# A change to a kernel

A Trainium2 kernel in raw Bass. Each change is traced through the code before it is run; then its result is given, and at the end why.

## The reference

~~~python
import numpy as np
import jax
import jax.numpy as jnp
def _softmax(x, axis=-1):
    return jax.nn.softmax(x, axis=axis)
def _gelu(x):
    return jax.nn.gelu(x, approximate=True)
def _silu(x):
    return jax.nn.silu(x)
def _sigmoid(x):
    return jax.nn.sigmoid(x)
def _layernorm(x, axis=-1, eps=1e-05):
    m = jnp.mean(x, axis=axis, keepdims=True)
    v = jnp.var(x, axis=axis, keepdims=True)
    return (x - m) / jnp.sqrt(v + eps)
def _scatter_add(tgt, idx, src, axis=0):
    return tgt.at[idx].add(src)
def _segment_sum(src, seg, n):
    return jax.ops.segment_sum(src, seg, n)
kernel_name = 'mk_adj_preln_d1_adj_r2_8a8af9'
def setup_inputs(seed: int=0):
    np.random.seed(seed)
    _w = jnp.asarray
    def _rec_inputs():
        import jax
        import jax.numpy as jnp
        _gk = jax.random.key(seed)
        x = -0.000929 + 1 * jax.random.normal(jax.random.fold_in(_gk, 1), (4096, 128), jnp.float32)
        _w = (1.0 + jnp.arange(4096, dtype=jnp.float32)) ** (-0.5)
        _w = _w / _w.mean()
        _pij = jnp.clip(0.00390625 * _w[:, None] * _w[None, :], 0.0, 1.0)
        _a = jax.random.uniform(jax.random.fold_in(_gk, 2), (4096, 4096)) < _pij
        _af = _a.astype(jnp.float32)
        _af = _af * jax.random.uniform(jax.random.fold_in(_gk, 3), (4096, 4096), jnp.float32, 0.05, 1)
        adj = _af
        return (x, adj)
    x, adj = _rec_inputs()
    def _L0_gnn_setup():
        import jax, jax.numpy as jnp
        import numpy as np
        N = 4096
        F_IN = 128
        F_OUT = 128
        ALPHA = 0.2
        NEG_INF = -9000000000000000.0
        def _signed_adj(key, n, p=0.002):
            r = jax.random.uniform(key, (n, n), dtype=jnp.float32)
            return jnp.where(r < p, 1.0, jnp.where(r > 1.0 - p, -1.0, 0.0)).astype(jnp.float32)
        key = jax.random.key(seed)
        k_h, k_na, k_ea, k_w, k_a = jax.random.split(key, 5)
        h = jax.random.normal(k_h, (N, F_IN), dtype=jnp.float32)
        node_adj = _signed_adj(k_na, N)
        edge_adj = _signed_adj(k_ea, N)
        lim_w = 1.414 * np.sqrt(6.0 / (F_IN + F_OUT))
        W = jax.random.uniform(k_w, (F_IN, F_OUT), dtype=jnp.float32, minval=-lim_w, maxval=lim_w)
        lim_a = 1.414 * np.sqrt(6.0 / (2 * F_OUT + 1))
        a = jax.random.uniform(k_a, (2 * F_OUT, 1), dtype=jnp.float32, minval=-lim_a, maxval=lim_a)
        return {'h': h, 'node_adj': node_adj, 'edge_adj': edge_adj, 'W': W, 'a': a}
    _L0_gnn_all = _L0_gnn_setup()
    _L0_gnn_in = {k: v for k, v in _L0_gnn_all.items() if k in ('W', 'a')}
    del _L0_gnn_all
    return {'x': x, 'adj': adj, 'L0_gnn_W': _L0_gnn_in['W'], 'L0_gnn_a': _L0_gnn_in['a']}
def reference(x, adj, L0_gnn_W, L0_gnn_a):
    import jax
    import jax.numpy as jnp
    def _L0_gnn_ref(h, node_adj, edge_adj, W, a):
        import jax, jax.numpy as jnp
        import numpy as np
        N = 4096
        F_IN = 128
        F_OUT = 128
        ALPHA = 0.2
        NEG_INF = -9000000000000000.0
        def _signed_adj(key, n, p=0.002):
            r = jax.random.uniform(key, (n, n), dtype=jnp.float32)
            return jnp.where(r < p, 1.0, jnp.where(r > 1.0 - p, -1.0, 0.0)).astype(jnp.float32)
        hw = h @ W
        pos = (node_adj > 0).astype(hw.dtype)
        neg = (node_adj < 0).astype(hw.dtype)
        h_plus = pos @ hw
        h_minus = neg @ hw
        a1, a2 = (a[:F_OUT], a[F_OUT:])
        e_plus = jax.nn.leaky_relu((h_plus @ a1 + h_minus @ a2)[:, 0], ALPHA)
        e_minus = jax.nn.leaky_relu((h_minus @ a1 + h_plus @ a2)[:, 0], ALPHA)
        scores = jnp.where(edge_adj > 0, e_plus[None, :], NEG_INF)
        scores = jnp.where(edge_adj < 0, e_minus[None, :], scores)
        attn = jax.nn.softmax(scores, axis=1)
        h_prime = attn * edge_adj @ hw
        return h_prime
    h = jnp.maximum(_layernorm(x, axis=-1), 0.0)
    x = x + _L0_gnn_ref(h, adj, adj, L0_gnn_W, L0_gnn_a)
    return x
_drawn_inputs = setup_inputs
def setup_inputs(seed=0):
    import zlib
    import numpy as np
    out = dict(_drawn_inputs(seed))
    spreads = {}
    factors = {}
    for name, (base, spread) in spreads.items():
        noise = np.random.default_rng([zlib.crc32(name.encode()), seed]).standard_normal(out[name].shape)
        drawn = base * np.exp(spread * noise) if base else spread * noise
        out[name] = jnp.asarray(drawn.astype(out[name].dtype))
    for name, factor in factors.items():
        out[name] = (out[name] * factor).astype(out[name].dtype)
    return out
~~~

## The kernel

This version passes the check below.

~~~python
import numpy as np
import concourse.bass as bass
from concourse import mybir
from contextlib import ExitStack
P = 128
FP32 = mybir.dt.float32
FP32R = mybir.dt.float32r
BF16 = mybir.dt.bfloat16
INT32 = mybir.dt.int32
ALU = mybir.AluOpType
ACT = mybir.ActivationFunctionType
AX = mybir.AxisListType
EPS = 1e-5
ALPHA = 0.2
Z_LOW, Z_HIGH = 1e-18, 1e30
SCORE_HIGH = 70.0
QT, CB = 4, 2
LOADED, MASKS, EVACUATED = 12, 4, 4
TRANSPOSED_BANKS, PRODUCT_BANK, SUMS_BANK = 4, 4, 6
POST_AFTER, F_AFTER, G_AFTER, OUTPUT_AFTER = 3, 5, 7, 8
MORE_AFTER = {2: (0, 0, 4), 4: (0, 4, 8)}
AHEAD, MASK_AHEAD = 3, 4
EARLY_MASKED, EARLY_TRANSPOSED, EARLY_EVACUATED = 8, 6, 4
F_COLS, U_COLS, ONE_COL, N_COLS = slice(0, 3), slice(3, 6), 6, 7
MASKED, PRODUCT, OUTPUT = "masked", "product", "output"
SCORES, MORE, FINAL = "scores", "more", "final"
class Item:
    def __init__(self, kind, visit, columns=None, pos=None):
        self.kind, self.visit, self.columns, self.pos = kind, visit, columns, pos
class Visit:
    def __init__(self, number, kind, q, known, columns):
        self.number, self.kind, self.q = number, kind, q
        if kind == SCORES:
            newest = max(known - 1, 0)
            masked = [Item(MASKED, self, c) for c in range(known, columns)]
            old = [Item(PRODUCT, self, c) for c in range(newest)]
            places = [(k / len(masked), it) for k, it in enumerate(masked)]
            places += [((k + 0.5) / len(old), it) for k, it in enumerate(old)]
            self.items = [it for _, it in sorted(places, key=lambda e: e[0])]
            self.items += [Item(PRODUCT, self, c) for c in range(newest, known)]
        else:
            self.items = [Item(PRODUCT, self, c) for c in range(known, columns)]
        for pos, it in enumerate(self.items):
            it.pos = pos
        self.chunks = len(self.items)
        self.sums_bank = SUMS_BANK + number % 2
        products = [it for it in self.items if it.kind == PRODUCT]
        self.first_product, self.last_product = (products[0], products[-1]) if products else (None, None)
def schedule(T):
    quads, per_quad, columns = T // QT, QT // CB, T // CB
    visits = []
    reached = [q * per_quad for q in range(quads)]
    for q in range(quads):
        visits.append(Visit(len(visits), SCORES, q, reached[q], columns))
        if q in MORE_AFTER:
            row, first, last = MORE_AFTER[q]
            assert first == reached[row] and last <= q * per_quad
            visits.append(Visit(len(visits), MORE, row, first, last))
            reached[row] = last
    for q in [0, 7, 1, 6, 2, 5, 3, 4]:
        visits.append(Visit(len(visits), FINAL, q, reached[q], columns))
    items, outputs, chunks = [], [], 0
    for visit in visits:
        for it in visit.items:
            items.append(it)
            chunks += 1
            if outputs and chunks == outputs[0][0]:
                items.append(Item(OUTPUT, outputs.pop(0)[1]))
        visit.chunks_done = chunks
        if visit.kind == FINAL:
            outputs.append((chunks + OUTPUT_AFTER, visit))
    items += [Item(OUTPUT, visit) for _, visit in outputs]
    chunk = mask = product = evacuated = outputs_done = 0
    for n, it in enumerate(items):
        it.n, it.chunk, it.mask, it.product, it.evacuated = n, chunk, mask, product, evacuated
        if it.kind == OUTPUT:
            it.number = outputs_done
            outputs_done += 1
        chunk += it.kind != OUTPUT
        mask += it.kind == MASKED
        product += it.kind == PRODUCT
        evacuated += it.kind != MASKED
    posts, fs, gs = {}, {}, {}
    for visit in visits:
        visit.n = visit.items[-1].n
        posts.setdefault(min(visit.n + POST_AFTER, len(items) - 2), []).append(visit)
        if visit.kind == SCORES:
            fs[visit.n + F_AFTER] = visit
            gs[visit.n + G_AFTER] = visit
        visit.adds = any(v.q == visit.q and v.first_product for v in visits[:visit.number])
    last_user = [None] * 6
    turn = 0
    for it in items:
        width = 2 if it.kind == PRODUCT else 1
        before = visits[it.visit.number - 1]
        free = it.visit.kind == SCORES and not (before.kind == MORE and it.n <= before.n + POST_AFTER + AHEAD + 1)
        starts = range(TRANSPOSED_BANKS + free + 1 - width)
        if it.n < EARLY_TRANSPOSED:
            starts = (0, 2)
        elif width == 1:
            starts = sorted(starts, key=lambda b: abs(b - 2))
        def since(b):
            return max([last_user[k].n for k in range(b, b + width) if last_user[k]] + [it.n - AHEAD - 1])
        it.bank = min(starts, key=since)
        it.users_before = {last_user[k] for k in range(it.bank, it.bank + width)} - {None}
        for k in range(it.bank, it.bank + width):
            last_user[k] = it
        if it is it.visit.first_product:
            it.visit.product_bank = PRODUCT_BANK + {SCORES: 1, MORE: 0, FINAL: turn % 2}[it.visit.kind]
            turn += it.visit.kind == FINAL
            it.visit.user_before = last_user[it.visit.product_bank]
            last_user[it.visit.product_bank] = it.visit
    return visits, items, posts, fs, gs
def shared_tensors(nc, ctx, T, F):
    def sb(name, shape, dt=FP32):
        return ctx.enter_context(nc.sbuf_tensor(name, shape, dt))
    class S:
        x_sb = sb("x_sb", [P, T, F])
        hw = sb("hw", [P, T, F])
        uv = sb("uv", [P, T, 2])
        ident = sb("ident", [P, P])
        ones = sb("ones", [P, P])
        flag = sb("flag", [P, 1], INT32)
    return S
def main_path(nc, S, x, adj, W, a, out):
    N, F = x.shape
    T = N // P
    CW = CB * P
    QW = QT * P
    CHUNK = CB * QW
    GRP = 4
    NG = T // GRP
    XG = 8
    visits, items, posts, fs, gs = schedule(T)
    chunks = [it for it in items if it.kind != OUTPUT]
    x_rows = x.rearrange("(t p) f -> p t f", p=P)
    out_rows = out.rearrange("(t p) f -> p t f", p=P)
    adj_rows = adj.rearrange("(t p) n -> p t n", p=P)
    x_sb, hw, uv, ident, ones = S.x_sb, S.hw, S.uv, S.ident, S.ones
    with ExitStack() as ctx:
        def sb(name, shape, dt=FP32):
            return ctx.enter_context(nc.sbuf_tensor(name, shape, dt))
        def sem(name):
            return ctx.enter_context(nc.semaphore(name))
        W_aug = sb("W_aug", [P, F + 2])
        W_T = sb("W_T", [P, F])
        a_sb = sb("a_sb", [P, 2])
        stats = sb("stats", [P, T, 6])
        mv = sb("mv", [P, T, 2])
        var_eps = sb("var_eps", [P, T])
        std = sb("std", [P, T])
        rstd0 = sb("rstd0", [P, T])
        newton = sb("newton", [P, T])
        rstd = sb("rstd", [P, T])
        mean_rstd = sb("mean_rstd", [P, T])
        hT = sb("hT", [P, 2, GRP * P])
        u_rest = sb("u_rest", [P, 2, T])
        ident_bf = sb("ident_bf", [P, P], BF16)
        loaded_rows = sb("loaded_rows", [P, LOADED, CHUNK])
        row_mask = sb("row_mask", [P, MASKS, CHUNK], BF16)
        high = sb("high", [P, EVACUATED, CHUNK], FP32R)
        low = sb("low", [P, EVACUATED, CHUNK], FP32R)
        mask = sb("mask", [P, EVACUATED, CHUNK], BF16)
        unused = sb("unused", [P, 2, CHUNK], BF16)
        G_high = sb("G_high", [P, T, F], FP32R)
        G_low = sb("G_low", [P, T, F], FP32R)
        cols = sb("cols", [P, T, N_COLS + 1], BF16)
        G_quad = sb("G_quad", [P, QT, F])
        f_quad = sb("f_quad", [P, QT])
        f_rest = sb("f_rest", [P, 2, QT])
        f_parts = sb("f_parts", [P, QT, 3], BF16)
        product_T = sb("product_T", [P, T * P])
        xn = product_T[:, :].rearrange("p (t f) -> p t f", f=F)
        out_rows_sb = sb("out_rows_sb", [P, 2, QT, F])
        sums = sb("sums", [P, T, N_COLS + 1])
        e_plus = sb("e_plus", [P, T])
        Z = sb("Z", [P, T])
        Z_held = sb("Z_held", [P, T])
        Z_inverse = sb("Z_inverse", [P, T])
        small = sb("small", [P, QT])
        least = sb("least", [P, T // QT * T // CB])
        first_max = sb("first_max", [P, 1])
        shift = sb("shift", [P, 1])
        scores = sb("scores", [P, QT])
        check = sb("check", [P, 4, T])
        verdict = sb("verdict", [P, 4])
        ps = ctx.enter_context(nc.psum_tensor("ps", [P, 8, 512], FP32))
        x_loaded = [sem(f"x_loaded{g}") for g in range(T // XG)]
        w_loaded = sem("w_loaded")
        ident_zero = sem("ident_zero")
        const_ready = sem("const_ready")
        wT_done = sem("wT_done")
        wT_copied = sem("wT_copied")
        wa_done = sem("wa_done")
        wa_copied = sem("wa_copied")
        var_ready = sem("var_ready")
        std_ready = sem("std_ready")
        norm_ready = sem("norm_ready")
        xn_ready = [sem(f"xn_ready{g}") for g in range(NG)]
        hT_done = sem("hT_done")
        hT_copied = sem("hT_copied")
        hw_done = sem("hw_done")
        hw_copied = sem("hw_copied")
        u_ready = sem("u_ready")
        dve_step = sem("dve_step")
        pool_step = sem("pool_step")
        chunk_loaded = [sem(f"chunk_loaded{s}") for s in range(LOADED)]
        row_masked = sem("row_masked")
        transposed = sem("transposed")
        first_read = sem("first_read")
        act_masked = sem("act_masked")
        checked = sem("checked")
        evacuated = sem("evacuated")
        multiplied = sem("multiplied")
        visit_posted = sem("visit_posted")
        first_max_ready = sem("first_max_ready")
        shift_ready = sem("shift_ready")
        scores_ready = sem("scores_ready")
        f_ready = sem("f_ready")
        G_high_ready = sem("G_high_ready")
        G_quad_ready = sem("G_quad_ready")
        cols_ready = sem("cols_ready")
        G_ready = sem("G_ready")
        row_bad = sem("row_bad")
        inverse_ready = sem("inverse_ready")
        out_transposed = sem("out_transposed")
        out_ready = sem("out_ready")
        all_bad = sem("all_bad")
        stored = [sem(f"stored{s}") for s in range(2)]
        NORM_DVE, NORM_ACT, NORM_POOL = (0, 2), (1, 3, 4), (5, 6, 7)
        FREE_QUAD = 1
        block = ctx.enter_context(nc.Block())
        @block.sync
        def _(sp):
            for k in range(T // XG):
                sp.dma_start(x_sb[:, k * XG:(k + 1) * XG, :],
                             x_rows[:, k * XG:(k + 1) * XG, :]).then_inc(x_loaded[k], 16)
            def store(it):
                sp.wait_ge(out_ready, it.number + 1)
                rows = slice(it.visit.q * QT, (it.visit.q + 1) * QT)
                sp.dma_start(out_rows[:, rows, :], out_rows_sb[:, it.number % 2, :, :])\
                    .then_inc(stored[it.number % 2], 16)
            outputs = [it for it in items if it.kind == OUTPUT]
            for it in chunks:
                s = it.chunk % LOADED
                while it.chunk >= LOADED and outputs and outputs[0].n < chunks[it.chunk - LOADED].n:
                    store(outputs.pop(0))
                if it.chunk >= LOADED:
                    last = chunks[it.chunk - LOADED]
                    if last.kind == MASKED:
                        sp.wait_ge(row_masked, last.mask + 1)
                    else:
                        sp.wait_ge(transposed, last.n + 1)
                sp.dma_start(loaded_rows[:, s, :].rearrange("p (t n) -> p t n", t=QT),
                             adj_rows[:, it.visit.q * QT:(it.visit.q + 1) * QT,
                                      it.columns * CW:(it.columns + 1) * CW]).then_inc(chunk_loaded[s], 16)
            for it in outputs:
                store(it)
            for s in range(2):
                sp.wait_ge(stored[s], 16 * (T // QT // 2))
        @block.gpsimd
        def _(pool):
            nc.gpsimd.memset(ident[:, :], 0.0).then_inc(ident_zero, 1)
            nc.gpsimd.memset(ones[:, :], 1.0).then_inc(const_ready, 1)
            pool.wait_ge(ident_zero, 1)
            nc.gpsimd.affine_select(out=ident[:, :], in_=ident[:, :], compare_op=ALU.not_equal, fill=1.0,
                                    base=0, pattern=[[-1, P]], channel_multiplier=1).then_inc(const_ready, 1)
            pool.wait_ge(const_ready, 2)
            nc.gpsimd.tensor_copy(ident_bf[:, :], ident[:, :]).then_inc(const_ready, 1)
            pool.wait_ge(norm_ready, 1)
            for g in NORM_POOL:
                for t in range(g * GRP, (g + 1) * GRP):
                    done = nc.gpsimd.tensor_scalar(xn[:, t, :], x_sb[:, t, :], mv[:, t, 0:1], rstd[:, t:t + 1],
                                                   ALU.subtract, ALU.mult)
                done.then_inc(xn_ready[g], 1)
            pool.wait_ge(first_max_ready, 1)
            nc.gpsimd.partition_all_reduce(shift[:, :], first_max[:, :], P, bass.bass_isa.ReduceOp.max)\
                .then_inc(shift_ready, 1)
            nc.gpsimd.memset(f_rest[:, :, :], 0.0).then_inc(G_ready, FREE_QUAD)
            with pool.Fori(0, T // QT) as q:
                steps = 5 * q
                pool.wait_ge(f_ready, q + 1)
                pool.wait_ge(G_ready, q + FREE_QUAD)
                nc.gpsimd.tensor_tensor(G_quad[:, :, :], hw[:, bass.ds(q * QT, QT), :],
                                        f_quad[:, :].unsqueeze(2).to_broadcast([P, QT, F]), ALU.mult)\
                    .then_inc(G_quad_ready, 1)
                rest = f_quad[:, :]
                for k in range(3):
                    nc.gpsimd.tensor_tensor(f_parts[:, :, k], rest, ones[:, 0:QT], ALU.mult).then_inc(pool_step, 1)
                    pool.wait_ge(pool_step, steps + 2 * k + 1)
                    if k < 2:
                        nc.gpsimd.tensor_tensor(f_rest[:, k, :], rest, f_parts[:, :, k], ALU.subtract)\
                            .then_inc(pool_step, 1)
                        pool.wait_ge(pool_step, steps + 2 * k + 2)
                        rest = f_rest[:, k, :]
                nc.gpsimd.tensor_copy(cols[:, bass.ds(q * QT, QT), F_COLS], f_parts[:, :, :]).then_inc(cols_ready, 1)
            pool.wait_ge(row_bad, 1)
            nc.gpsimd.partition_all_reduce(verdict[:, 3:4], verdict[:, 2:3], P, bass.bass_isa.ReduceOp.max)\
                .then_inc(all_bad, 1)
        @block.scalar
        def _(act):
            act.dma_start(W_aug[:, 0:F], W[:, :]).then_inc(w_loaded, 16)
            for c in range(2):
                act.dma_start(a_sb[:, c:c + 1], a[c * F:(c + 1) * F, :]).then_inc(w_loaded, 16)
            act.wait_ge(wT_done, 1)
            nc.scalar.activation(W_T[:, :], ps[:, 1, 0:F], ACT.Copy).then_inc(wT_copied, 1)
            act.wait_ge(wa_done, 1)
            nc.scalar.activation(W_aug[:, F:F + 2], ps[:, 3, 0:2], ACT.Copy).then_inc(wa_copied, 1)
            act.wait_ge(var_ready, 1)
            nc.scalar.activation(std[:, :], var_eps[:, :], ACT.Sqrt).then_inc(std_ready, 1)
            def evacuate(it):
                s = it.chunk % EVACUATED
                if it.kind != OUTPUT:
                    act.wait_ge(transposed, it.n + 1)
                    if it.chunk >= EVACUATED:
                        act.wait_ge(multiplied, it.chunk - EVACUATED + 1)
                        if chunks[it.chunk - EVACUATED].kind == PRODUCT:
                            act.wait_ge(checked, chunks[it.chunk - EVACUATED].product + 1)
                if it.kind == MASKED:
                    nc.scalar.activation(mask[:, s, :], ps[:, it.bank, :].bitcast(BF16), ACT.Copy).then_inc(first_read, 1)
                elif it.kind == PRODUCT:
                    nc.scalar.activation(high[:, s, :], ps[:, it.bank:it.bank + 2, :].rearrange("p b n -> p (b n)"),
                                         ACT.Copy).then_inc(first_read, 1)
                    act.wait_ge(first_read, it.chunk + 1)
                    nc.scalar.activation(mask[:, s, :], high[:, s, :].bitcast(FP32), ACT.Sign).then_inc(act_masked, 1)
            def normalize(g):
                for t in range(g * GRP, (g + 1) * GRP):
                    done = nc.scalar.activation(xn[:, t, :], x_sb[:, t, :], ACT.Relu, bias=mean_rstd[:, t:t + 1],
                                                scale=rstd[:, t:t + 1])
                done.then_inc(xn_ready[g], 1)
            def copy_hT(g):
                act.wait_ge(hT_done, g + 1)
                if g >= 2:
                    act.wait_ge(hw_done, g - 1)
                nc.scalar.activation(hT[:, g % 2, :], ps[:, 1 + 2 * (g % 2), :], ACT.Relu).then_inc(hT_copied, 1)
            act.wait_ge(norm_ready, 1)
            normalize(1)
            evacuate(items[0])
            copy_hT(0)
            normalize(3)
            copy_hT(1)
            normalize(4)
            copy_hT(2)
            evacuate(items[1])
            copy_hT(3)
            copy_hT(4)
            evacuate(items[2])
            copy_hT(5)
            copy_hT(6)
            evacuate(items[3])
            copy_hT(7)
            for it in items:
                if it.n >= EARLY_EVACUATED:
                    evacuate(it)
                if it.n in fs:
                    q = fs[it.n].q
                    act.wait_ge(scores_ready, q + 1)
                    if q >= 1:
                        act.wait_ge(cols_ready, q)
                    nc.scalar.activation(f_quad[:, :], scores[:, :], ACT.Exp).then_inc(f_ready, 1)
                    act.wait_ge(f_ready, q + 1)
                    for k in range(QT):
                        done = nc.scalar.activation(G_high[:, q * QT + k, :], hw[:, q * QT + k, :], ACT.Copy,
                                                    scale=f_quad[:, k:k + 1])
                    done.then_inc(G_high_ready, 1)
        @block.tensor
        def _(pe):
            pe.wait_ge(const_ready, 3)
            pe.wait_ge(w_loaded, 48)
            nc.tensor.transpose(ps[:, 1, 0:F], W_aug[:, 0:F], ident[:, :]).then_inc(wT_done, 1)
            pe.wait_ge(wT_copied, 1)
            nc.tensor.matmul(ps[:, 3, 0:2], W_T[:, :], a_sb[:, :], start=True, stop=True).then_inc(wa_done, 1)
            pe.wait_ge(wa_copied, 1)
            def project(g):
                pe.wait_ge(hT_copied, g + 1)
                if g >= 2:
                    pe.wait_ge(hw_copied, g - 1)
                for k in range(GRP):
                    b = 4 + 2 * (g % 2) + k // 2
                    o = 256 * (k % 2)
                    mm = nc.tensor.matmul(ps[:, b, o:o + F + 2], hT[:, g % 2, k * P:(k + 1) * P], W_aug[:, :],
                                          start=True, stop=True)
                mm.then_inc(hw_done, 1)
            def wait_released(user):
                if user in visits:
                    pe.wait_ge(visit_posted, user.number + 1)
                elif user.kind == MASKED:
                    pe.wait_ge(first_read, user.chunk + 1)
                else:
                    pe.wait_ge(evacuated, user.evacuated + 1)
            def transpose(it):
                if it.kind == PRODUCT:
                    pe.wait_ge(chunk_loaded[it.chunk % LOADED], 16 * (it.chunk // LOADED + 1))
                elif it.kind == MASKED:
                    pe.wait_ge(row_masked, it.mask + 1)
                else:
                    pe.wait_ge(visit_posted, it.visit.number + 1)
                for user in sorted(it.users_before, key=lambda user: user.n):
                    wait_released(user)
                if it.kind == OUTPUT:
                    for k in range(QT):
                        row = it.visit.q * QT + k
                        tr = nc.tensor.transpose(ps[:, it.bank, k * P:(k + 1) * P], product_T[:, row * P:(row + 1) * P],
                                                 ident[:, :])
                else:
                    for j in range(CB):
                        for k in range(QT):
                            at = slice(k * CW + j * P, k * CW + (j + 1) * P)
                            to = j * QW + k * P
                            if it.kind == PRODUCT:
                                tr = nc.tensor.transpose(ps[:, it.bank + to // 512, to % 512:to % 512 + P],
                                                         loaded_rows[:, it.chunk % LOADED, at], ident[:, :])
                            else:
                                tr = nc.tensor.transpose(ps[:, it.bank, :].bitcast(BF16)[:, to:to + P],
                                                         row_mask[:, it.mask % MASKS, at], ident_bf[:, :])
                tr.then_inc(transposed, 1)
            def transpose_xn(g):
                pe.wait_ge(xn_ready[g], 1)
                if g >= 2:
                    pe.wait_ge(hT_copied, g - 1)
                for k in range(GRP):
                    tr = nc.tensor.transpose(ps[:, 1 + 2 * (g % 2), k * P:(k + 1) * P], xn[:, g * GRP + k, :], ident[:, :])
                tr.then_inc(hT_done, 1)
            early = 0
            for g in range(NG + 1):
                if g % 2 == 0 and early < EARLY_TRANSPOSED:
                    for it in items[early:max(early + 1, 2)]:
                        transpose(it)
                        early += 1
                if g < NG:
                    transpose_xn(g)
                if g >= 1:
                    project(g - 1)
            for it in items[early:EARLY_TRANSPOSED]:
                transpose(it)
            pe.wait_ge(hw_copied, NG)
            pe.wait_ge(u_ready, 1)
            def multiply(it):
                visit = it.visit
                c, s = it.columns, it.chunk % EVACUATED
                if it.pos == 0 and visit.number >= 2:
                    pe.wait_ge(visit_posted, visit.number - 1)
                if it is visit.first_product and visit.user_before:
                    wait_released(visit.user_before)
                if it.kind == MASKED:
                    pe.wait_ge(first_read, it.chunk + 1)
                else:
                    pe.wait_ge(evacuated, it.evacuated + 1)
                    pe.wait_ge(G_ready, c * CB // QT + 1 + FREE_QUAD)
                    for j in range(CB):
                        at = slice(j * QW, (j + 1) * QW)
                        b = c * CB + j
                        for m, (left, right) in enumerate(((G_high, high), (G_low, high), (G_high, low))):
                            nc.tensor.matmul(ps[:, visit.product_bank, :], left[:, b, :], right[:, s, at],
                                             start=it is visit.first_product and j == 0 and m == 0,
                                             stop=it is visit.last_product and j == CB - 1 and m == 2)
                    pe.wait_ge(cols_ready, c * CB // QT + 1)
                    pe.wait_ge(act_masked, it.product + 1)
                if visit.kind != SCORES:
                    used = F_COLS
                else:
                    used = slice(0 if it.kind == PRODUCT else U_COLS.start, N_COLS)
                for j in range(CB):
                    for k in range(QT):
                        at = slice(j * QW + k * P, j * QW + (k + 1) * P)
                        mm = nc.tensor.matmul(ps[:, visit.sums_bank, k * 8 + used.start:k * 8 + used.stop], mask[:, s, at],
                                              cols[:, c * CB + j, used], start=it.pos == 0 and j == 0 and k == 0,
                                              stop=it.pos == visit.chunks - 1 and j == CB - 1, skip_group_check=True)
                mm.then_inc(multiplied, 1)
            last = items[-1]
            for it in items:
                if EARLY_TRANSPOSED <= it.n + AHEAD < last.n:
                    transpose(items[it.n + AHEAD])
                if it.kind != OUTPUT:
                    multiply(it)
            transpose(last)
        @block.vector
        def _(v):
            steps = [0]
            def link(ins, step=None):
                if step is None:
                    steps[0] += 1
                    step = steps[0]
                ins.then_inc(dve_step, 1)
                v.wait_ge(dve_step, step)
            nc.vector.memset(cols[:, :, ONE_COL], 1.0)
            for g in range(T // XG):
                v.wait_ge(x_loaded[g], 16)
                for t in range(g * XG, (g + 1) * XG):
                    last = nc.vector.bn_stats(stats[:, t, :], x_sb[:, t, :])
            link(last)
            for t in range(T):
                last = nc.vector.bn_aggr(mv[:, t, :], stats[:, t, :])
            link(last)
            nc.vector.tensor_scalar(var_eps[:, :], mv[:, :, 1], EPS, None, ALU.add).then_inc(var_ready, 1)
            masked = [it for it in items if it.kind == MASKED]
            def mask_rows(it):
                v.wait_ge(chunk_loaded[it.chunk % LOADED], 16 * (it.chunk // LOADED + 1))
                if it.mask >= MASKS:
                    v.wait_ge(transposed, masked[it.mask - MASKS].n + 1)
                nc.vector.tensor_scalar(row_mask[:, it.mask % MASKS, :], loaded_rows[:, it.chunk % LOADED, :],
                                        0.0, None, ALU.is_gt).then_inc(row_masked, 1)
            def copy_hw(g):
                v.wait_ge(hw_done, g + 1)
                b = 4 + 2 * (g % 2)
                src = ps[:, b:b + 2, :].rearrange("p b (h c) -> p (b h) c", h=2)
                nc.vector.tensor_copy(hw[:, g * GRP:(g + 1) * GRP, :], src[:, :, 0:F])
                nc.vector.tensor_copy(uv[:, g * GRP:(g + 1) * GRP, :], src[:, :, F:F + 2]).then_inc(hw_copied, 1)
            mask_rows(masked[0])
            mask_rows(masked[1])
            v.wait_ge(std_ready, 1)
            link(nc.vector.reciprocal(rstd0[:, :], std[:, :]))
            link(nc.vector.tensor_tensor(newton[:, :], rstd0[:, :], rstd0[:, :], ALU.mult))
            link(nc.vector.tensor_tensor(newton[:, :], newton[:, :], var_eps[:, :], ALU.mult))
            link(nc.vector.tensor_scalar(newton[:, :], newton[:, :], -0.5, 1.5, ALU.mult, ALU.add))
            link(nc.vector.tensor_tensor(rstd[:, :], rstd0[:, :], newton[:, :], ALU.mult))
            nc.vector.scalar_tensor_tensor(mean_rstd[:, :], mv[:, :, 0], -1.0, rstd[:, :], ALU.mult, ALU.mult)\
                .then_inc(norm_ready, 1)
            for g in NORM_DVE:
                for t in range(g * GRP, (g + 1) * GRP):
                    last = nc.vector.tensor_scalar(xn[:, t, :], x_sb[:, t, :], mv[:, t, 0:1], rstd[:, t:t + 1],
                                                   ALU.subtract, ALU.mult)
                last.then_inc(xn_ready[g], 1)
            mask_rows(masked[2])
            mask_rows(masked[3])
            copy_hw(0)
            copy_hw(1)
            mask_rows(masked[4])
            copy_hw(2)
            copy_hw(3)
            mask_rows(masked[5])
            copy_hw(4)
            mask_rows(masked[6])
            copy_hw(5)
            mask_rows(masked[7])
            copy_hw(6)
            copy_hw(7)
            v.wait_ge(hw_copied, NG)
            rest = uv[:, :, 0]
            for k in range(3):
                part = cols[:, :, U_COLS.start + k]
                copied = nc.vector.tensor_copy(part, rest)
                if k < 2:
                    link(copied)
                    link(nc.vector.tensor_tensor(u_rest[:, k, :], rest, part, ALU.subtract))
                    rest = u_rest[:, k, :]
                else:
                    copied.then_inc(u_ready, 1)
            def post(visit):
                q = visit.q
                rows = slice(q * QT, (q + 1) * QT)
                mask_sums = ps[:, visit.sums_bank, 0:8 * QT].rearrange("p (k c) -> p k c", c=8)
                all_T = product_T[:, q * QW:(q + 1) * QW]
                v.wait_ge(multiplied, visit.chunks_done)
                if visit.kind == SCORES:
                    link(nc.vector.tensor_reduce(small[:, :], mask_sums[:, :, U_COLS], AX.X, ALU.add))
                    link(nc.vector.scalar_tensor_tensor(e_plus[:, rows], small[:, :], ALPHA, small[:, :],
                                                        ALU.mult, ALU.max))
                    if q == 0:
                        nc.vector.reduce_max(first_max[:, :], e_plus[:, rows], AX.X).then_inc(first_max_ready, 1)
                        v.wait_ge(shift_ready, 1)
                    else:
                        v.wait_ge(f_ready, q)
                    nc.vector.tensor_scalar(scores[:, :], e_plus[:, rows], shift[:, 0:1], SCORE_HIGH,
                                            ALU.subtract, ALU.min).then_inc(scores_ready, 1)
                if visit.first_product:
                    product = ps[:, visit.product_bank, :]
                    if visit.adds:
                        nc.vector.tensor_tensor(all_T, product, all_T, ALU.add)
                    else:
                        nc.vector.tensor_copy(all_T, product)
                if visit.kind == SCORES:
                    used = slice(0 if visit.first_product else U_COLS.start, N_COLS)
                    done = nc.vector.tensor_copy(sums[:, rows, used], mask_sums[:, :, used])
                elif visit.adds:
                    done = nc.vector.tensor_tensor(sums[:, rows, F_COLS], mask_sums[:, :, F_COLS],
                                                   sums[:, rows, F_COLS], ALU.add)
                else:
                    done = nc.vector.tensor_copy(sums[:, rows, F_COLS], mask_sums[:, :, F_COLS])
                if visit.kind == FINAL:
                    link(done)
                    link(nc.vector.tensor_reduce(Z[:, rows], sums[:, rows, F_COLS], AX.X, ALU.add))
                    link(nc.vector.tensor_scalar(Z_held[:, rows], Z[:, rows], Z_LOW, None, ALU.max))
                    done = nc.vector.reciprocal(Z_inverse[:, rows], Z_held[:, rows])
                done.then_inc(visit_posted, 1)
            def finish(it):
                s = it.chunk % EVACUATED
                if it.kind == OUTPUT:
                    v.wait_ge(transposed, it.n + 1)
                    v.wait_ge(visit_posted, it.visit.number + 1)
                    if it.number >= 2:
                        v.wait_ge(stored[it.number % 2], 16 * (it.number // 2))
                    for k in range(QT):
                        row = it.visit.q * QT + k
                        done = nc.vector.scalar_tensor_tensor(
                            out_rows_sb[:, it.number % 2, k, :], ps[:, it.bank, k * P:(k + 1) * P],
                            Z_inverse[:, row:row + 1], x_sb[:, row, :], ALU.mult, ALU.add)
                    done.then_inc(out_ready, 1)
                    v.wait_ge(out_ready, it.number + 1)
                    done = nc.vector.memset(small[:, 0:1], 0.0)
                if it.kind == PRODUCT:
                    v.wait_ge(first_read, it.chunk + 1)
                    done = nc.vector.tensor_tensor(low[:, s, :], ps[:, it.bank:it.bank + 2, :].rearrange("p b n -> p (b n)"),
                                                   high[:, s, :].bitcast(FP32), ALU.subtract)
                done.then_inc(evacuated, 1)
                if it.kind == PRODUCT:
                    v.wait_ge(act_masked, it.product + 1)
                    if it.product >= 2:
                        v.wait_ge(checked, it.product - 1)
                    nc.vector.tensor_scalar(unused[:, it.product % 2, :], mask[:, s, :], 1.0, 0.0, ALU.mult, ALU.min,
                                            accum_out=least[:, it.product:it.product + 1]).then_inc(checked, 1)
            for it in items:
                ahead = it.n + MASK_AHEAD
                if EARLY_MASKED <= ahead < len(items) and items[ahead].kind == MASKED:
                    mask_rows(items[ahead])
                if it.kind != MASKED:
                    finish(it)
                for visit in posts.get(it.n, []):
                    post(visit)
                if it.n in gs:
                    q = gs[it.n].q
                    rows = slice(q * QT, (q + 1) * QT)
                    v.wait_ge(G_quad_ready, q + 1)
                    v.wait_ge(G_high_ready, q + 1)
                    nc.vector.tensor_tensor(G_low[:, rows, :], G_quad[:, :, :], G_high[:, rows, :].bitcast(FP32),
                                            ALU.subtract).then_inc(G_ready, 1)
            link(nc.vector.tensor_scalar(check[:, 0, :], Z[:, :], Z_LOW, None, ALU.is_ge))
            nc.vector.tensor_scalar(check[:, 1, :], Z[:, :], Z_HIGH, None, ALU.is_le)
            nc.vector.tensor_scalar(check[:, 2, :], sums[:, :, ONE_COL], 0.0, None, ALU.is_gt)
            link(nc.vector.tensor_reduce(verdict[:, 0:1], least[:, :], AX.X, ALU.min))
            nc.vector.tensor_scalar(verdict[:, 1:2], verdict[:, 0:1], 0.0, None, ALU.is_lt)
            link(nc.vector.tensor_tensor(check[:, 3, :], check[:, 0, :], check[:, 1, :], ALU.mult))
            link(nc.vector.tensor_tensor(check[:, 0, :], check[:, 2, :], check[:, 3, :], ALU.is_gt))
            link(nc.vector.tensor_reduce(verdict[:, 0:1], check[:, 0, :], AX.X, ALU.max))
            nc.vector.tensor_tensor(verdict[:, 2:3], verdict[:, 0:1], verdict[:, 1:2], ALU.max).then_inc(row_bad, 1)
            v.wait_ge(all_bad, 1)
            link(nc.vector.tensor_copy(S.flag[:, :], verdict[:, 3:4]))
def general_path(nc, S, adj, out):
    N = adj.shape[0]
    T, F = S.hw.shape[1], S.hw.shape[2]
    BIG = 2.0 ** 53
    GRP = 4
    NG = T // GRP
    hw, uv, x_sb, ident, ones = S.hw, S.uv, S.x_sb, S.ident, S.ones
    out_rows = out.rearrange("(t p) f -> p t f", p=P)
    adj_rows = adj.rearrange("(t p) n -> p t n", p=P)
    with ExitStack() as ctx:
        def sb(name, shape, dt=FP32):
            return ctx.enter_context(nc.sbuf_tensor(name, shape, dt))
        def sem(name):
            return ctx.enter_context(nc.semaphore(name))
        bcast = sb("bcast", [P, 2, N])
        row = sb("row", [P, N])
        t1 = sb("t1", [P, N])
        t2 = sb("t2", [P, N])
        prob = sb("prob", [P, N])
        probT = sb("probT", [P, N])
        diag = sb("diag", [P, 2, P])
        part = sb("part", [P, 4])
        e_raw = sb("e_raw", [P, T, 2])
        e_sc = sb("e_sc", [P, T, 2])
        stat = sb("stat", [P, 4])
        out_t = sb("out_t", [P, F])
        gps = ctx.enter_context(nc.psum_tensor("gps", [P, 8, 512], FP32))
        g_diag = sem("g_diag")
        g_bc = sem("g_bc")
        g_bcc = sem("g_bcc")
        g_row = sem("g_row")
        g_rowused = sem("g_rowused")
        g_dve = sem("g_dve")
        g_t = sem("g_t")
        g_p = sem("g_p")
        g_q = sem("g_q")
        g_qT = sem("g_qT")
        g_qTc = sem("g_qTc")
        g_prod = sem("g_prod")
        g_out = sem("g_out")
        g_stored = sem("g_stored")
        block = ctx.enter_context(nc.Block())
        def flagged(engine):
            return engine.value_load(S.flag[0:1, 0:1], min_val=0, max_val=1)
        @block.sync
        def _(sp):
            with sp.If(flagged(sp)):
                with sp.Fori(0, T) as i:
                    sp.wait_ge(g_rowused, i + 1)
                    sp.dma_start(row[:, :], adj_rows[:, bass.ds(i, 1), :].rearrange("p a n -> p (a n)")).then_inc(g_row, 16)
                with sp.Fori(0, T) as i:
                    sp.wait_ge(g_rowused, i + 1 + T)
                    sp.dma_start(row[:, :], adj_rows[:, bass.ds(i, 1), :].rearrange("p a n -> p (a n)")).then_inc(g_row, 16)
                    sp.wait_ge(g_out, i + 1)
                    sp.dma_start(out_rows[:, bass.ds(i, 1), :], out_t[:, :].rearrange("p (a f) -> p a f", a=1)).then_inc(g_stored, 16)
                sp.wait_ge(g_stored, 16 * T)
        @block.scalar
        def _(act):
            with act.If(flagged(act)):
                with act.Fori(0, T) as i:
                    act.wait_ge(g_t, i + 1)
                    nc.scalar.activation(prob[:, :], t1[:, :], ACT.Exp, bias=stat[:, 1:2], scale=-BIG,
                                         accum_out=stat[:, 2:3]).then_inc(g_p, 1)
                    for g in range(NG):
                        act.wait_ge(g_qT, i * NG + g + 1)
                        nc.scalar.activation(probT[:, g * 512:(g + 1) * 512], gps[:, g % 4, :],
                                             ACT.Copy).then_inc(g_qTc, 1)
        @block.tensor
        def _(pe):
            with pe.If(flagged(pe)):
                for r in range(2):
                    with pe.Fori(0, T) as i:
                        pe.wait_ge(g_diag, i + 1 + r * T)
                        for c in range(2):
                            mm = nc.tensor.matmul(gps[:, c, 0:P], ones[:, :], diag[:, c, :], start=True, stop=True)
                        mm.then_inc(g_bc, 1)
                with pe.Fori(0, T) as i:
                    pe.wait_ge(g_q, i + 1)
                    for g in range(NG):
                        if g >= 4:
                            pe.wait_ge(g_qTc, i * NG + g - 3)
                        for k in range(GRP):
                            b = g * GRP + k
                            tr = nc.tensor.transpose(gps[:, g % 4, k * P:(k + 1) * P], t2[:, b * P:(b + 1) * P], ident[:, :])
                        tr.then_inc(g_qT, 1)
                    pe.wait_ge(g_qTc, i * NG + NG)
                    for b in range(T):
                        mm = nc.tensor.matmul(gps[:, 5, 0:F], probT[:, b * P:(b + 1) * P], hw[:, b, :],
                                              start=b == 0, stop=b == T - 1)
                    mm.then_inc(g_prod, 1)
        @block.vector
        def _(v):
            with v.If(flagged(v)):
                m = [0]
                def glink(ins, i, K, j):
                    ins.then_inc(g_dve, 1)
                    v.wait_ge(g_dve, m[0] + i * K + j)
                def broadcast(src, r):
                    with v.Fori(0, T) as i:
                        glink(nc.vector.tensor_copy(part[:, 0:2], src[:, bass.ds(i, 1), :].rearrange("p a c -> p (a c)")), i, 2, 1)
                        for c in range(2):
                            d = nc.vector.tensor_scalar(diag[:, c, :], ident[:, :], part[:, c:c + 1], None, ALU.mult)
                        d.then_inc(g_diag, 1)
                        v.wait_ge(g_bc, i + 1 + r * T)
                        glink(nc.vector.tensor_copy(bcast[:, :, bass.ds(i * P, P)], gps[:, 0:2, 0:P]), i, 2, 2)
                    m[0] += 2 * T
                broadcast(uv, 0)
                nc.vector.memset(part[:, :], 0.0).then_inc(g_rowused, 1)
                with v.Fori(0, T) as i:
                    v.wait_ge(g_row, i * 16 + 16)
                    for k, (cmp, c) in enumerate(((ALU.is_gt, 0), (ALU.is_lt, 1), (ALU.is_lt, 0), (ALU.is_gt, 1))):
                        last = nc.vector.scalar_tensor_tensor(t1[:, :], row[:, :], 0.0, bcast[:, c, :], cmp, ALU.mult,
                                                              accum_out=part[:, k:k + 1])
                        if k < 3:
                            glink(last, i, 5, k + 1)
                    last.then_inc(g_rowused, 1)
                    v.wait_ge(g_rowused, i + 2)
                    glink(nc.vector.tensor_reduce(stat[:, 0:2], part[:, :].rearrange("p (s k) -> p s k", k=2), AX.X, ALU.add), i, 5, 4)
                    glink(nc.vector.scalar_tensor_tensor(e_raw[:, bass.ds(i, 1), :].rearrange("p a c -> p (a c)"), stat[:, 0:2], ALPHA,
                                                         stat[:, 0:2], ALU.mult, ALU.max), i, 5, 5)
                m[0] += 5 * T
                glink(nc.vector.tensor_scalar(e_sc[:, :, :], e_raw[:, :, :], 1.0 / BIG, None, ALU.mult), 0, 0, 1)
                m[0] += 1
                broadcast(e_sc, 1)
                with v.Fori(0, T) as i:
                    v.wait_ge(g_row, i * 16 + 16 + 16 * T)
                    nc.vector.scalar_tensor_tensor(t1[:, :], row[:, :], 0.0, bcast[:, 0, :], ALU.is_le, ALU.subtract)
                    glink(nc.vector.scalar_tensor_tensor(t2[:, :], row[:, :], 0.0, bcast[:, 1, :], ALU.is_ge, ALU.subtract), i, 5, 1)
                    glink(nc.vector.tensor_tensor(t1[:, :], t1[:, :], t2[:, :], ALU.min), i, 5, 2)
                    glink(nc.vector.tensor_reduce(stat[:, 0:1], t1[:, :], AX.X, ALU.min), i, 5, 3)
                    nc.vector.tensor_scalar(stat[:, 1:2], stat[:, 0:1], BIG, None, ALU.mult).then_inc(g_t, 1)
                    v.wait_ge(g_p, i + 1)
                    nc.vector.tensor_tensor(t2[:, :], prob[:, :], row[:, :], ALU.mult).then_inc(g_q, 1)
                    v.wait_ge(g_q, i + 1)
                    glink(nc.vector.reciprocal(stat[:, 3:4], stat[:, 2:3]), i, 5, 4)
                    glink(nc.vector.tensor_copy(part[:, 0:1], stat[:, 3:4]), i, 5, 5)
                    nc.vector.memset(part[:, 1:2], 0.0).then_inc(g_rowused, 1)
                    v.wait_ge(g_prod, i + 1)
                    nc.vector.scalar_tensor_tensor(out_t[:, :], gps[:, 5, 0:F], stat[:, 3:4],
                                                   x_sb[:, bass.ds(i, 1), :].rearrange("p a f -> p (a f)"),
                                                   ALU.mult, ALU.add).then_inc(g_out, 1)
                    v.wait_ge(g_stored, i * 16 + 16)
def build(nc, x, adj, W, a, out):
    N, F = x.shape
    with ExitStack() as ctx:
        S = shared_tensors(nc, ctx, N // P, F)
        main_path(nc, S, x, adj, W, a, out)
        general_path(nc, S, adj, out)
_INS = ['x', 'adj', 'L0_gnn_W', 'L0_gnn_a']
def kernel(**inputs):
    import concourse.bacc as bacc
    from concourse.bass_utils import run_bass_kernel_spmd as run
    nc = bacc.Bacc("TRN2", target_bir_lowering=False, num_devices=1)
    arrays, args = {}, []
    for name in _INS:
        arr = np.ascontiguousarray(inputs[name])
        arrays[f"in_{name}"] = arr
        args.append(nc.dram_tensor(f"in_{name}", arr.shape, mybir.dt.from_np(arr.dtype), kind="ExternalInput").ap())
    out = nc.dram_tensor("out_0", inputs["x"].shape, mybir.dt.float32, kind="ExternalOutput").ap()
    build(nc, *args, out)
    res = run(nc, [arrays], core_ids=[0])
    return res.results[0]["out_0"]
~~~

## The check

Each version is built for the chip and then run in the instruction-level simulator with its race detector on. The run must end, and the outputs must be finite and agree with the reference within bounds. A version can fail by a data race, a semaphore race, a deadlock, NaN or inf, wrong values, a read of memory that it has not written, or a refusal by the build. The simulator fills memory that was never written with NaN and refuses most reads of bytes that still belong to an earlier tile.

## Change 1, to the kernel above

~~~diff
--- before.py
+++ after.py
@@ -15,15 +15,14 @@
 Z_LOW, Z_HIGH = 1e-18, 1e30
 SCORE_HIGH = 70.0
 QT, CB = 4, 2
+SCORES, FINAL = "scores", "final"
 LOADED, MASKS, EVACUATED = 12, 4, 4
-TRANSPOSED_BANKS, PRODUCT_BANK, SUMS_BANK = 4, 4, 6
+TRANSPOSED_BANKS, PRODUCT_BANKS, SUMS_BANK = {SCORES: 5, FINAL: 4}, {SCORES: (5, 5), FINAL: (4, 5)}, 6
 POST_AFTER, F_AFTER, G_AFTER, OUTPUT_AFTER = 3, 5, 7, 8
-MORE_AFTER = {2: (0, 0, 4), 4: (0, 4, 8)}
 AHEAD, MASK_AHEAD = 3, 4
 EARLY_MASKED, EARLY_TRANSPOSED, EARLY_EVACUATED = 8, 6, 4
 F_COLS, U_COLS, ONE_COL, N_COLS = slice(0, 3), slice(3, 6), 6, 7
 MASKED, PRODUCT, OUTPUT = "masked", "product", "output"
-SCORES, MORE, FINAL = "scores", "more", "final"
 class Item:
     def __init__(self, kind, visit, columns=None, pos=None):
         self.kind, self.visit, self.columns, self.pos = kind, visit, columns, pos
@@ -44,21 +43,14 @@
             it.pos = pos
         self.chunks = len(self.items)
         self.sums_bank = SUMS_BANK + number % 2
+        self.product_bank = PRODUCT_BANKS[kind][number % 2]
         products = [it for it in self.items if it.kind == PRODUCT]
         self.first_product, self.last_product = (products[0], products[-1]) if products else (None, None)
 def schedule(T):
     quads, per_quad, columns = T // QT, QT // CB, T // CB
-    visits = []
-    reached = [q * per_quad for q in range(quads)]
-    for q in range(quads):
-        visits.append(Visit(len(visits), SCORES, q, reached[q], columns))
-        if q in MORE_AFTER:
-            row, first, last = MORE_AFTER[q]
-            assert first == reached[row] and last <= q * per_quad
-            visits.append(Visit(len(visits), MORE, row, first, last))
-            reached[row] = last
-    for q in [0, 7, 1, 6, 2, 5, 3, 4]:
-        visits.append(Visit(len(visits), FINAL, q, reached[q], columns))
+    order = [(SCORES, q) for q in range(quads)]
+    order += [(FINAL, quads - (k + 1) // 2 if k % 2 else k // 2) for k in range(quads)]
+    visits = [Visit(v, kind, q, q * per_quad, columns) for v, (kind, q) in enumerate(order)]
     items, outputs, chunks = [], [], 0
     for visit in visits:
         for it in visit.items:
@@ -87,14 +79,10 @@
         if visit.kind == SCORES:
             fs[visit.n + F_AFTER] = visit
             gs[visit.n + G_AFTER] = visit
-        visit.adds = any(v.q == visit.q and v.first_product for v in visits[:visit.number])
     last_user = [None] * 6
-    turn = 0
     for it in items:
         width = 2 if it.kind == PRODUCT else 1
-        before = visits[it.visit.number - 1]
-        free = it.visit.kind == SCORES and not (before.kind == MORE and it.n <= before.n + POST_AFTER + AHEAD + 1)
-        starts = range(TRANSPOSED_BANKS + free + 1 - width)
+        starts = range(TRANSPOSED_BANKS[it.visit.kind] + 1 - width)
         if it.n < EARLY_TRANSPOSED:
             starts = (0, 2)
         elif width == 1:
@@ -106,8 +94,6 @@
         for k in range(it.bank, it.bank + width):
             last_user[k] = it
         if it is it.visit.first_product:
-            it.visit.product_bank = PRODUCT_BANK + {SCORES: 1, MORE: 0, FINAL: turn % 2}[it.visit.kind]
-            turn += it.visit.kind == FINAL
             it.visit.user_before = last_user[it.visit.product_bank]
             last_user[it.visit.product_bank] = it.visit
     return visits, items, posts, fs, gs
@@ -223,7 +209,6 @@
         G_ready = sem("G_ready")
         row_bad = sem("row_bad")
         inverse_ready = sem("inverse_ready")
-        out_transposed = sem("out_transposed")
         out_ready = sem("out_ready")
         all_bad = sem("all_bad")
         stored = [sem(f"stored{s}") for s in range(2)]
@@ -565,14 +550,14 @@
                                             ALU.subtract, ALU.min).then_inc(scores_ready, 1)
                 if visit.first_product:
                     product = ps[:, visit.product_bank, :]
-                    if visit.adds:
+                    if visit.kind == FINAL and q:
                         nc.vector.tensor_tensor(all_T, product, all_T, ALU.add)
                     else:
                         nc.vector.tensor_copy(all_T, product)
                 if visit.kind == SCORES:
                     used = slice(0 if visit.first_product else U_COLS.start, N_COLS)
                     done = nc.vector.tensor_copy(sums[:, rows, used], mask_sums[:, :, used])
-                elif visit.adds:
+                elif q:
                     done = nc.vector.tensor_tensor(sums[:, rows, F_COLS], mask_sums[:, :, F_COLS],
                                                    sums[:, rows, F_COLS], ALU.add)
                 else:
~~~

### Trace

Step 1. The hunks, in order.
- Constants: `MORE`, `MORE_AFTER` and `PRODUCT_BANK` go. `TRANSPOSED_BANKS` becomes 5 for SCORES and 4 for FINAL. `PRODUCT_BANKS` becomes (5, 5) for SCORES and (4, 5) for FINAL.
- `Visit.__init__`: `product_bank` comes from kind and number parity.
- `schedule`, visit list: 8 SCORES then 8 FINAL, each with known = `q * per_quad`.
- `schedule`, post positions: `visit.adds` is removed.
- `schedule`, bank choice: `starts` depends only on kind, and the `turn` logic goes.
- Semaphore `out_transposed` is removed.
- `post`: `visit.adds` is replaced by `visit.kind == FINAL and q`, and by `q`.

Step 2. Do the names resolve? `SCORES, FINAL` is defined above the dictionaries that use it. `multiply` tests only `visit.kind != SCORES`, and `post` tests only SCORES and FINAL. Both uses of `adds` are replaced. `out_transposed` had no wait and no increment. No stale name remains.

Step 3. Visit list with T=32: quads=8, per_quad=2, columns=16. FINAL order for k=0..7: 0, 8-1=7, 1, 6, 2, 5, 3, 4, the same as the old list. SCORES q has 16-2q MASKED and 2q PRODUCT items. FINAL q has 16-2q PRODUCT items, columns 2q to 15. Each row quad therefore meets all 16 columns once. Products total 56+72=128, and `least` has 8*32//2=128 columns, so each column is written before the `reduce` with `ALU.min`.

Step 4. Is every sum initialised before an add? For FINAL q>=1, SCORES q had a first product, so `tensor_copy(all_T, product)` ran and `sums[:, rows, used]` was copied with `used` starting at 0. For q=0, SCORES has no product, and FINAL copies both `all_T` and F_COLS. The one case that formerly added, q=0 after MORE, now holds all 16 columns in one accumulation group. The values agree.

Step 5. Is the add ordered after the older copy on the same engine? The tightest pair is q=7: SCORES is visit 7, FINAL is visit 9. At position 0 of visit 9 the PE does `pe.wait_ge(visit_posted, visit.number - 1)`, value 8, which is the post of visit 7. DVE then waits `multiplied` for the end of visit 9. The chain DVE, PE, DVE orders the read.

Step 6. Bank 5 through SCORES. Visit 1 finds `last_user[5]` as None, and early `project` use of banks 4 to 7 is closed by `pe.wait_ge(hw_copied, NG)`. Visits 2 to 7 have the previous visit as `user_before`, so the PE waits for its post. Can that hang? Visit 7 is the tightest: its masked item sits at place 0 and its first product at 0.038, position 1. With n0 the last item of visit 6, the PE stands at n0+2 and has transposed through n0+5. The post follows `finish(n0+3)`, which needs ACT to evacuate n0+3, which needs multiplied chunk n0-1. All are behind the PE, so no cycle forms.

Step 7. Bank 4 as a transpose bank in SCORES. Single-width starts are `range(5)`, banks 0 to 4. Product starts are `range(4)`, the last pair being 3 and 4. Items below 6 stay in banks 0 and 2. Later transposes come after the wait on `hw_copied`. No SCORES visit accumulates in bank 4, so the restriction formerly needed after MORE has no counterpart.

Step 8. Handover of bank 4 to visit 8. Could an unread transpose still lie there? Items 128 onward are FINAL and start within four banks; an OUTPUT's visit is also FINAL. At item 128, `user_before = last_user[4]` is the last score item that used the bank. The multiply calls `wait_released`: `first_read` for a masked item, `evacuated` for a product. DVE's evacuation itself follows `v.wait_ge(first_read, it.chunk + 1)`, so both readers have finished. Here that item is masked item 119, so the wait needs ACT through 119, with chunk 115 long multiplied. The overwrite is closed.

Step 9. FINAL product banks by number: 8→4, 9→5, 10→4, up to 15→5. Visit 9 waits on visit 7 and visit 10 on visit 8. Sums banks alternate 6 and 7 by number, guarded by the post two visits back. The short visit 9 holds items 144 and 145. Visit 8 ends at 143 and is posted after `finish(146)`, while multiply of 146 waits for that post. Transpose of 149 comes first and reuses the banks of 147, which needs DVE through 147. The post at 146 needs only the 144 chunks already multiplied, and evacuation of 147 needs only chunk 143. Everything advances.

Step 10. Are G and the columns ready in time? In SCORES 7, the G of quad 6 is first needed by column 12, near the visit's end, while `gs` fires at the seventh item. In visit 8, columns 14 and 15 (items 142 and 143) need `G_ready` 9. Visit 7 ends at 127, `fs` fires at 132 and `gs` at 134. ACT at 132 needs `scores_ready` from the post at 130. There is no loop back to column 14.

Step 11. Output tail. Chunks per FINAL visit are 16, 2, 14, 4, 12, 6, 10, 8, ending at 200. Outputs are due at 152, 154, 168, 172, 184, 190 and 200, with the last at the end; items number 208. Visit 15 ends at n=205 and its post sits at min(208, 206)=206. Item 206 is visit 14's output, transposed at loop 203 after the post at 200. The last transpose, 207, waits for visit 15's post. Output 2 needs store 0, which SP issues while loading chunk 164, ahead of 168. The stores keep up.

Step 12. PSUM flags. SCORES position 0 is always masked and carries `start` at k=0. The Trainium skill's PSUM page says such a start clears the bits of the whole bank over the written quadrants, so the F columns are overwritten by their first product matmul. FINAL starts on its first product in the product bank and at position 0 in the sums bank. Two open groups never share a bank.

Step 13. Weighing. No fault appears in any hunk. The riskiest access is visit 8's accumulation into bank 4 right after score transposes, closed by `wait_released(visit.user_before)`. The change also lengthens the FINAL 0 group, with the same arithmetic up to fp32 order. The forecast is a pass.

Verdict before the run: it passes the check (chance of passing: 93 in 100).

### Result

The version passed the check.

## Why change 1 passed

A near version gave wrong values:

~~~text
output 0 (4096, 128): relative error 2.903e+01 (under 2e-2 is asked for); farthest at (2180, 89): 4163.8662109375 for -1.9822509288787842
~~~

From that version to this one:

~~~diff
--- before.py
+++ after.py
@@ -210,5 +210,4 @@
         row_bad = sem("row_bad")
         inverse_ready = sem("inverse_ready")
-        out_transposed = sem("out_transposed")
         out_ready = sem("out_ready")
         all_bad = sem("all_bad")
@@ -552,5 +551,5 @@
                 if visit.first_product:
                     product = ps[:, visit.product_bank, :]
-                    if q:
+                    if visit.kind == FINAL and q:
                         nc.vector.tensor_tensor(all_T, product, all_T, ALU.add)
                     else:
~~~

The most breakable place is the first write of `product_T` for each row quad, because that buffer is not empty: `xn = product_T[:, :].rearrange(...)` puts the normalised rows in the same bytes. SCORES visits 1 to 7 each have a first product, so their post must overwrite. `if visit.kind == FINAL and q:` sends SCORES visits 1 to 7 to `tensor_copy(all_T, product)` and lets only FINAL 1 to 7 add. FINAL 0 also copies, since SCORES 0 has no product.

The near version tests only `if q:`. Its SCORES 1 to 7 add the product to leftover `xn`, and the FINAL visit adds on top. The bytes were written and the accesses ordered, so the message is wrong values rather than NaN or a race. The farthest element, row 2180, lies in row tile 17, quad 4, one of the quads that add wrongly. `Z_inverse` then scales the leftover, which likely explains 4163.87 (not run separately).

The rule comes from the code: the first contribution of a quad must overwrite. The removed `out_transposed` had no wait or increment and is inert.

On a chip. No chip run of this version is shown, and a pass in the simulator leaves that open.

The trace in hindsight. The forecast was right. Step 4 decided it: SCORES q>=1 copies, FINAL q>=1 adds, FINAL 0 copies. It did not mention that `product_T` still holds `xn`, which is what an early add would have picked up.

Step 4 is false in one phrase: "The one case that formerly added, q=0 after MORE". With `MORE_AFTER = {2: (0, 0, 4), 4: (0, 4, 8)}`, quad 0 formerly added twice, in the second MORE visit and in FINAL 0; FINAL 1 to 7 added as well. Its conclusion stands.

The last sentence of step 12 is too broad: a sums bank accumulates the columns of four row tiles at once, at `k * 8`, under the one start at `k == 0`. What holds is that two visits never accumulate in one bank at the same time.

Other counts recomputed agree: 56+72=128 products, items 128, 142 to 147 and 206, `G_ready` 9, store 0 at chunk 164. The pass settles, for the simulator, the doubts about bank 4 and possible cycles in steps 6 to 9.

To carry over. When a change rewrites the condition that chooses between copying and adding into an accumulator, list for every visit kind and index which write comes first, and check what the buffer's bytes held before, including under an aliased name.
